# Shift of the per-batch projection slots in the cross-attention task timetable

A Trainium2 kernel in Tile, reviewed for correctness before it was run.

## The reference

~~~python
import numpy as np
import jax
import jax.numpy as jnp
def _softmax(x, axis=-1):
    return jax.nn.softmax(x, axis=axis)
def _gelu(x):
    return jax.nn.gelu(x, approximate=True)
def _silu(x):
    return jax.nn.silu(x)
def _sigmoid(x):
    return jax.nn.sigmoid(x)
def _layernorm(x, axis=-1, eps=1e-05):
    m = jnp.mean(x, axis=axis, keepdims=True)
    v = jnp.var(x, axis=axis, keepdims=True)
    return (x - m) / jnp.sqrt(v + eps)
def _scatter_add(tgt, idx, src, axis=0):
    return tgt.at[idx].add(src)
def _segment_sum(src, seg, n):
    return jax.ops.segment_sum(src, seg, n)
kernel_name = 'mk_xattn_ffn_d1_seqx_r4_f78b94'
def setup_inputs(seed: int=0):
    np.random.seed(seed)
    _w = jnp.asarray
    def _rec_inputs():
        import jax
        import jax.numpy as jnp
        _rk = jax.random.key(seed)
        x = 7.22e-05 + 1 * jax.random.normal(jax.random.fold_in(_rk, 1), (4, 512, 256), jnp.float32)
        _lenS = 512 - jax.random.randint(jax.random.fold_in(_rk, 7), (4,), 0, max(1, 512 // 4) + 1, jnp.int32)
        _lenS2 = 1024 - jax.random.randint(jax.random.fold_in(_rk, 8), (4,), 0, max(1, 1024 // 4) + 1, jnp.int32)
        _ctx_1024P = jax.random.normal(jax.random.fold_in(_rk, 11), (4, 16, 256), jnp.float32)
        _ctx_1024c = jax.random.dirichlet(jax.random.fold_in(_rk, 511), 0.3 * jnp.ones((16,), jnp.float32), (4, 1024))
        _ctx_1024t = jnp.einsum('bsk,bkd->bsd', _ctx_1024c, _ctx_1024P)
        _ctx_1024t = _ctx_1024t * jax.lax.rsqrt(jnp.mean(jnp.square(_ctx_1024t)) + 1e-12) * 0.953939
        ctx_1024 = 4.13588e-05 + 0.999923 * (_ctx_1024t + 0.3 * jax.random.normal(jax.random.fold_in(_rk, 611), (4, 1024, 256), jnp.float32))
        _validS = jnp.arange(512)[None, :] < _lenS[:, None]
        _validS2 = jnp.arange(1024)[None, :] < _lenS2[:, None]
        _causal = jnp.tril(jnp.ones((512, 512), dtype=bool))
        mask_BxS2_ik0 = jnp.where(jnp.broadcast_to(_validS2[:, :], (4, 1024)), 0, 1).astype(jnp.int32)
        return (x, ctx_1024, mask_BxS2_ik0)
    x, ctx_1024, mask_BxS2_ik0 = _rec_inputs()
    def _L0_xattn_setup():
        import jax, jax.numpy as jnp
        import numpy as np
        B, S, D, H = (4, 512, 256, 16)
        DK = D // H
        def _rope(x):
            s, d = (x.shape[-2], x.shape[-1])
            inv_freq = 1.0 / 10000.0 ** (jnp.arange(0, d, 2, dtype=jnp.float32) / d)
            angles = jnp.arange(s, dtype=jnp.float32)[:, None] * inv_freq[None, :]
            ang = jnp.repeat(angles, 2, axis=-1)
            cos, sin = (jnp.cos(ang), jnp.sin(ang))
            xp = x.reshape(*x.shape[:-1], d // 2, 2)
            rot = jnp.stack((-xp[..., 1], xp[..., 0]), axis=-1).reshape(x.shape)
            return x * cos + rot * sin
        key = jax.random.key(seed)
        ks = jax.random.split(key, 8)
        scale = 1.0 / np.sqrt(D)
        return {'q': jax.random.normal(ks[0], (B, S, D), dtype=jnp.float32), 'k': jax.random.normal(ks[1], (B, S, D), dtype=jnp.float32), 'v': jax.random.normal(ks[2], (B, S, D), dtype=jnp.float32), 'mask': jax.random.randint(ks[3], (B, S), 0, 2, dtype=jnp.int32), 'w_q': jax.random.normal(ks[4], (D, D), dtype=jnp.float32) * scale, 'w_k': jax.random.normal(ks[5], (D, D), dtype=jnp.float32) * scale, 'w_v': jax.random.normal(ks[6], (D, D), dtype=jnp.float32) * scale, 'w_o': jax.random.normal(ks[7], (D, D), dtype=jnp.float32) * scale}
    _L0_xattn_all = _L0_xattn_setup()
    _L0_xattn_in = {k: v for k, v in _L0_xattn_all.items() if k in ('w_q', 'w_k', 'w_v', 'w_o')}
    del _L0_xattn_all
    def _L0_ffn_setup():
        import jax, jax.numpy as jnp
        import numpy as np
        EPS = 1e-05
        NUM_HEADS = 16
        NUM_KV_HEADS = 4
        NUM_EXPERTS = 8
        TOP_K = 2
        def _layernorm(x, w, b):
            mu = jnp.mean(x, axis=-1, keepdims=True)
            var = jnp.mean((x - mu) ** 2, axis=-1, keepdims=True)
            return (x - mu) * jax.lax.rsqrt(var + EPS) * w + b
        key = jax.random.key(seed)
        ks = jax.random.split(key, 8)
        S, B, H = (256, 4, 256)
        F = 512
        hd = H // NUM_HEADS
        qkv_out = (NUM_HEADS + 2 * NUM_KV_HEADS) * hd
        w_scale = 0.02
        return {'hidden_states': jax.random.normal(ks[0], (S, B, H), jnp.float32), 'ln1_weight': jnp.ones((H,), jnp.float32), 'ln1_bias': jnp.zeros((H,), jnp.float32), 'ln2_weight': jnp.ones((H,), jnp.float32), 'ln2_bias': jnp.zeros((H,), jnp.float32), 'qkv_weight': jax.random.normal(ks[1], (qkv_out, H), jnp.float32) * w_scale, 'proj_weight': jax.random.normal(ks[2], (H, H), jnp.float32) * w_scale, 'router_weight': jax.random.normal(ks[3], (NUM_EXPERTS, H), jnp.float32) * w_scale, 'moe_w1': jax.random.normal(ks[4], (NUM_EXPERTS, H, F), jnp.float32) * w_scale, 'moe_w2': jax.random.normal(ks[5], (NUM_EXPERTS, F, H), jnp.float32) * w_scale}
    _L0_ffn_all = _L0_ffn_setup()
    _L0_ffn_in = {k: v for k, v in _L0_ffn_all.items() if k in ('ln1_weight', 'ln1_bias', 'ln2_weight', 'ln2_bias', 'qkv_weight', 'proj_weight', 'router_weight', 'moe_w1', 'moe_w2')}
    del _L0_ffn_all
    return {'x': x, 'ctx_1024': ctx_1024, 'mask_BxS2_ik0': mask_BxS2_ik0, 'L0_xattn_w_q': _L0_xattn_in['w_q'], 'L0_xattn_w_k': _L0_xattn_in['w_k'], 'L0_xattn_w_v': _L0_xattn_in['w_v'], 'L0_xattn_w_o': _L0_xattn_in['w_o'], 'L0_ffn_ln1_weight': _L0_ffn_in['ln1_weight'], 'L0_ffn_ln1_bias': _L0_ffn_in['ln1_bias'], 'L0_ffn_ln2_weight': _L0_ffn_in['ln2_weight'], 'L0_ffn_ln2_bias': _L0_ffn_in['ln2_bias'], 'L0_ffn_qkv_weight': _L0_ffn_in['qkv_weight'], 'L0_ffn_proj_weight': _L0_ffn_in['proj_weight'], 'L0_ffn_router_weight': _L0_ffn_in['router_weight'], 'L0_ffn_moe_w1': _L0_ffn_in['moe_w1'], 'L0_ffn_moe_w2': _L0_ffn_in['moe_w2']}
def reference(x, ctx_1024, mask_BxS2_ik0, L0_xattn_w_q, L0_xattn_w_k, L0_xattn_w_v, L0_xattn_w_o, L0_ffn_ln1_weight, L0_ffn_ln1_bias, L0_ffn_ln2_weight, L0_ffn_ln2_bias, L0_ffn_qkv_weight, L0_ffn_proj_weight, L0_ffn_router_weight, L0_ffn_moe_w1, L0_ffn_moe_w2):
    import jax
    import jax.numpy as jnp
    def _L0_xattn_ref(q, k, v, mask, w_q, w_k, w_v, w_o):
        import jax, jax.numpy as jnp
        import numpy as np
        B, S, D, H = (4, 512, 256, 16)
        DK = D // H
        def _rope(x):
            s, d = (x.shape[-2], x.shape[-1])
            inv_freq = 1.0 / 10000.0 ** (jnp.arange(0, d, 2, dtype=jnp.float32) / d)
            angles = jnp.arange(s, dtype=jnp.float32)[:, None] * inv_freq[None, :]
            ang = jnp.repeat(angles, 2, axis=-1)
            cos, sin = (jnp.cos(ang), jnp.sin(ang))
            xp = x.reshape(*x.shape[:-1], d // 2, 2)
            rot = jnp.stack((-xp[..., 1], xp[..., 0]), axis=-1).reshape(x.shape)
            return x * cos + rot * sin
        def split_heads(x):
            b, s, _ = x.shape
            return x.reshape(b, s, H, DK).transpose(0, 2, 1, 3)
        query = split_heads(q @ w_q.T)
        key_ = split_heads(k @ w_k.T)
        value = split_heads(v @ w_v.T)
        query = _rope(query)
        key_ = _rope(key_)
        scores = jnp.einsum('bhqd,bhkd->bhqk', query, key_) / np.sqrt(DK)
        scores = jnp.where(mask[:, None, None, :] == 0, -10000.0, scores)
        attn = jax.nn.softmax(scores, axis=-1)
        x = jnp.einsum('bhqk,bhkd->bhqd', attn, value)
        x = x.transpose(0, 2, 1, 3).reshape(q.shape[0], -1, H * DK)
        return x @ w_o.T
    def _L0_ffn_ref(hidden_states, ln1_weight, ln1_bias, ln2_weight, ln2_bias, qkv_weight, proj_weight, router_weight, moe_w1, moe_w2):
        import jax, jax.numpy as jnp
        import numpy as np
        EPS = 1e-05
        NUM_HEADS = 16
        NUM_KV_HEADS = 4
        NUM_EXPERTS = 8
        TOP_K = 2
        def _layernorm(x, w, b):
            mu = jnp.mean(x, axis=-1, keepdims=True)
            var = jnp.mean((x - mu) ** 2, axis=-1, keepdims=True)
            return (x - mu) * jax.lax.rsqrt(var + EPS) * w + b
        S, B, H = hidden_states.shape
        hd = H // NUM_HEADS
        rep = NUM_HEADS // NUM_KV_HEADS
        scale = 1.0 / hd ** 0.5
        ln1_out = _layernorm(hidden_states, ln1_weight, ln1_bias)
        qkv = jnp.einsum('sbh,oh->sbo', ln1_out, qkv_weight)
        q = qkv[..., :NUM_HEADS * hd].reshape(S, B, NUM_HEADS, hd)
        k = qkv[..., NUM_HEADS * hd:(NUM_HEADS + NUM_KV_HEADS) * hd].reshape(S, B, NUM_KV_HEADS, hd)
        v = qkv[..., (NUM_HEADS + NUM_KV_HEADS) * hd:].reshape(S, B, NUM_KV_HEADS, hd)
        k = jnp.repeat(k, rep, axis=2)
        v = jnp.repeat(v, rep, axis=2)
        scores = jnp.einsum('sbhd,tbhd->bhst', q, k) * scale
        causal = jnp.tril(jnp.ones((S, S), bool))
        scores = jnp.where(causal, scores, jnp.finfo(scores.dtype).min)
        probs = jax.nn.softmax(scores, axis=-1)
        attn = jnp.einsum('bhst,tbhd->sbhd', probs, v).reshape(S, B, H)
        proj_out = jnp.einsum('sbh,oh->sbo', attn, proj_weight)
        hidden_after_attn = hidden_states + proj_out
        ln2_out = _layernorm(hidden_after_attn, ln2_weight, ln2_bias)
        x = ln2_out.reshape(-1, H)
        logits = jnp.einsum('th,eh->te', x, router_weight)
        gate = jax.nn.softmax(logits, axis=-1)
        top_probs, top_idx = jax.lax.top_k(gate, TOP_K)
        h_mid = jax.nn.gelu(jnp.einsum('th,ehf->etf', x, moe_w1))
        expert_out = jnp.einsum('etf,efh->eth', h_mid, moe_w2)
        e_ids = jnp.arange(NUM_EXPERTS)[:, None, None]
        weights = jnp.sum(jnp.where(top_idx[None] == e_ids, top_probs[None], 0.0), axis=-1)
        moe_out = jnp.einsum('eth,et->th', expert_out, weights).reshape(S, B, H)
        return hidden_after_attn + moe_out
    x = x + _L0_xattn_ref(_layernorm(x, axis=-1), ctx_1024, ctx_1024, mask_BxS2_ik0, L0_xattn_w_q, L0_xattn_w_k, L0_xattn_w_v, L0_xattn_w_o)
    x = x + _L0_ffn_ref(_layernorm(x, axis=-1), L0_ffn_ln1_weight, L0_ffn_ln1_bias, L0_ffn_ln2_weight, L0_ffn_ln2_bias, L0_ffn_qkv_weight, L0_ffn_proj_weight, L0_ffn_router_weight, L0_ffn_moe_w1, L0_ffn_moe_w2)
    return x
_drawn_inputs = setup_inputs
def setup_inputs(seed=0):
    import zlib
    import numpy as np
    out = dict(_drawn_inputs(seed))
    spreads = {'L0_ffn_ln1_weight': (1.0, 0.6),
     'L0_ffn_ln1_bias': (0.0, 0.8),
     'L0_ffn_ln2_weight': (1.0, 0.6),
     'L0_ffn_ln2_bias': (0.0, 0.8)}
    factors = {'L0_ffn_router_weight': 6.762, 'L0_ffn_moe_w1': 6.035, 'L0_ffn_moe_w2': 5.846}
    for name, (base, spread) in spreads.items():
        noise = np.random.default_rng([zlib.crc32(name.encode()), seed]).standard_normal(out[name].shape)
        drawn = base * np.exp(spread * noise) if base else spread * noise
        out[name] = jnp.asarray(drawn.astype(out[name].dtype))
    for name, factor in factors.items():
        out[name] = (out[name] * factor).astype(out[name].dtype)
    return out
~~~

## The kernel before

This version read memory that it had not written, or went out of bounds:

~~~text
RuntimeError: Attempt to read data for sbuf tensor mv_155 (id: 23) accessed memory that's uninitialized
~~~

~~~python
from contextlib import ExitStack
import concourse.bass as bass
import concourse.tile as tile
from concourse import mybir
from concourse._compat import with_exitstack
F32 = mybir.dt.float32
I32 = mybir.dt.int32
AF = mybir.ActivationFunctionType
ALU = mybir.AluOpType
AX = mybir.AxisListType
PSUM = bass.MemoryType.PSUM
P = 128
B, S, SK, D = 4, 512, 1024, 256
H, DK, KVH, REP = 16, 16, 4, 4
E, F = 8, 512
NQT = S // P
NKC = SK // P
NC = H // 4
KC = D // P
EPS = 1e-5
SCALE = 0.25
MASKED = -40000.0
LOWEST = -3.0e38
AHEAD = 10
COMPUTE = {
    mybir.EngineType.PE,
    mybir.EngineType.Activation,
    mybir.EngineType.DVE,
    mybir.EngineType.Pool,
}
C_ROPE = 0
C_FOLD = C_ROPE + SK
C_ID = C_FOLD + P
C_DEN = C_ID + P
C_SPREAD = C_DEN + NC * H
C_KROWS = C_SPREAD + NC * P
C_QROW = C_KROWS + P
C_MAXROW = C_QROW + P
C_RANK = C_MAXROW + P
C_END = C_RANK + E
def _step(gens):
    for g in list(gens):
        if next(g, StopIteration) is StopIteration:
            gens.remove(g)
def _finish(gens):
    while gens:
        _step(gens)
@with_exitstack
def kernel_body(
    ctx: ExitStack,
    tc: tile.TileContext,
    x: bass.AP,
    ctxT: bass.AP,
    mask: bass.AP,
    wq: bass.AP,
    wk: bass.AP,
    wv: bass.AP,
    wo: bass.AP,
    ln1_w: bass.AP,
    ln1_b: bass.AP,
    ln2_w: bass.AP,
    ln2_b: bass.AP,
    qkv_w: bass.AP,
    proj_w: bass.AP,
    router_w: bass.AP,
    moe_w1: bass.AP,
    moe_w2: bass.AP,
    consts: bass.AP,
    out: bass.AP,
):
    nc = tc.nc
    cpool = ctx.enter_context(tc.tile_pool(name="cpool", bufs=1))
    cst = cpool.tile([P, C_END], F32, name="cst")
    nc.sync.dma_start(out=cst, in_=consts)
    rope = cst[:, C_ROPE : C_ROPE + SK]
    ident = cst[:, C_ID : C_ID + P]
    rank = cst[:, C_RANK : C_RANK + E]
    eps = cpool.tile([P, 1], F32, name="eps")
    nc.gpsimd.memset(eps, EPS)
    xt = cpool.tile([P, B, NQT, D], F32, name="xt")
    def layer_norm(pool, dst, src, n, tag):
        st = pool.tile([P, n, 6], F32, tag=f"st{tag}", name=f"st{tag}")
        mv = pool.tile([P, n, 2], F32, tag=f"mv{tag}", name=f"mv{tag}")
        rs = pool.tile([P, n], F32, tag=f"rs{tag}", name=f"rs{tag}")
        for i in range(n):
            nc.vector.bn_stats(st[:, i, :], src(i))
            nc.vector.bn_aggr(mv[:, i, :], st[:, i, :])
        nc.scalar.activation(rs, mv[:, :, 1], AF.Sqrt, bias=eps)
        nc.vector.reciprocal(rs, rs)
        for i in range(n):
            nc.vector.tensor_scalar(
                dst(i), src(i), mv[:, i, 0:1], rs[:, i : i + 1], ALU.subtract, ALU.mult
            )
    with ExitStack() as actx:
        wpool = actx.enter_context(tc.tile_pool(name="aw", bufs=1))
        p1 = actx.enter_context(tc.tile_pool(name="a1", bufs=1))
        p2 = actx.enter_context(tc.tile_pool(name="a2", bufs=2))
        p3 = actx.enter_context(tc.tile_pool(name="a3", bufs=3))
        psw = actx.enter_context(tc.tile_pool(name="apsw", bufs=4, space=PSUM))
        pss = actx.enter_context(tc.tile_pool(name="apss", bufs=3, space=PSUM))
        pso = actx.enter_context(tc.tile_pool(name="apso", bufs=1, space=PSUM))
        actx.enter_context(tc.manual_schedule(engines=COMPUTE))
        def work(name):
            return psw.tile([P, 512], F32, tag="w", name=name)
        ctx_sb = {}
        def load_ctx(b):
            ctx_sb[b] = p1.tile([P, KC, SK], F32, tag="ctx", name=f"ctx{b}")
            for h in range(2):
                cols = slice(h * 512, (h + 1) * 512)
                nc.sync.dma_start(
                    out=ctx_sb[b][:, :, cols],
                    in_=ctxT[b].rearrange("(c p) s -> p c s", p=P)[:, :, cols],
                )
        wkp_sb = wpool.tile([P, KC, NC, P], F32, name="wkp_sb")
        wqp_sb = wpool.tile([P, KC, NC, P], F32, name="wqp_sb")
        wkv_sb = wpool.tile([P, KC, 2 * D], F32, name="wkv_sb")
        wo_sb = wpool.tile([P, KC, D], F32, name="wo_sb")
        mask_sb = wpool.tile([B * NKC, P], I32, name="mask_sb")
        nc.scalar.dma_start(out=wkp_sb, in_=wk.rearrange("(c p) g m -> p c g m", p=P))
        nc.scalar.dma_start(
            out=wkv_sb[:, :, D : 2 * D], in_=wv.rearrange("(c p) m -> p c m", p=P)
        )
        nc.scalar.dma_start(out=mask_sb, in_=mask.rearrange("b (k p) -> (b k) p", p=P))
        nc.scalar.dma_start(out=wqp_sb, in_=wq.rearrange("(c p) g m -> p c g m", p=P))
        load_ctx(0)
        for b in range(B):
            nc.sync.dma_start(out=xt[:, b], in_=x[b].rearrange("(t p) d -> p t d", p=P))
        for h in range(H):
            c, r = divmod(DK * h, P)
            g, j = divmod(h, 4)
            nc.sync.dma_start(
                out=wo_sb[r : r + DK, c, :], in_=wo[g, 32 * j : 32 * j + DK, :]
            )
        for c in range(KC):
            nc.gpsimd.tensor_copy(
                wkv_sb[:, c, 0:D].rearrange("p (h d) -> p h d", d=DK),
                wkp_sb[:, c].rearrange("p g (j s d) -> p (g j) s d", s=2, d=DK)[:, :, 0, :],
            )
        kaug = wpool.tile([P, 2, NKC, H, 2 * DK], F32, name="kaug")
        vaug = wpool.tile([P, 2, NKC, H, 2 * DK], F32, name="vaug")
        qaug = wpool.tile([P, 2, NQT, H, 2 * DK], F32, name="qaug")
        for s in range(2):
            nc.gpsimd.memset(kaug[:, s, :, :, DK:], 0.0)
            nc.gpsimd.memset(kaug[:, s, :, :, DK : DK + 1], 1.0)
            nc.gpsimd.memset(qaug[:, s, :, :, DK:], 0.0)
            nc.gpsimd.memset(qaug[:, s, :, :, DK + 1 : DK + 2], 1.0)
            nc.gpsimd.memset(vaug[:, s, :, :, DK:], 1.0)
        fac = wpool.tile([P, NKC, 2 * DK], F32, name="fac")
        ps = work("psfac")
        for h in range(2):
            for i in range(4):
                kc = 4 * h + i
                nc.tensor.transpose(
                    ps[:, i * P : (i + 1) * P], rope[:, kc * P : (kc + 1) * P], ident
                )
            nc.vector.tensor_copy(
                fac[:, 4 * h : 4 * h + 4, :],
                ps.rearrange("p (i m) -> p i m", m=P)[:, :, 0 : 2 * DK],
            )
            ps = work("psfac2") if h == 0 else ps
        keep = wpool.tile([B * NKC, P], F32, name="keep")
        nc.vector.tensor_scalar(keep, mask_sb, 0.0, None, ALU.not_equal)
        ps = work("psmask")
        nc.tensor.transpose(ps[:, 0 : B * NKC], keep, ident[0 : B * NKC, 0 : B * NKC])
        kept = wpool.tile([P, B * NKC], F32, name="kept")
        nc.vector.tensor_copy(kept, ps[:, 0 : B * NKC])
        lost = wpool.tile([P, B * NKC], F32, name="lost")
        nc.vector.tensor_scalar(lost, kept, 0.0, MASKED, ALU.is_equal, ALU.mult)
        st = wpool.tile([P, B * NQT, 6], F32, name="st")
        mv = wpool.tile([P, B * NQT, 2], F32, name="mv")
        rs = wpool.tile([P, B * NQT], F32, name="rs")
        def statistics(b):
            for i in range(b * NQT, (b + 1) * NQT):
                nc.vector.bn_stats(st[:, i, :], xt[:, b, i % NQT, :])
                nc.vector.bn_aggr(mv[:, i, :], st[:, i, :])
        def roots(b0, b1):
            r = rs[:, b0 * NQT : b1 * NQT]
            nc.scalar.activation(r, mv[:, b0 * NQT : b1 * NQT, 1], AF.Sqrt, bias=eps)
            nc.vector.reciprocal(r, r)
        def rotate(engine, dst, src, f, name):
            a = p2.tile([P, H, DK], F32, tag="ra", name=f"ra{name}")
            r = p2.tile([P, H, DK], F32, tag="rb", name=f"rb{name}")
            def over(x):
                return x.unsqueeze(1).to_broadcast([P, H, x.shape[-1]])
            engine.tensor_tensor(a, src, over(f[:, 0:DK]), ALU.mult)
            for i in range(2):
                engine.tensor_tensor(
                    r[:, :, i::2],
                    src[:, :, 1 - i :: 2],
                    over(f[:, DK + i : 2 * DK : 2]),
                    ALU.mult,
                )
            engine.tensor_tensor(dst, a, r, ALU.add)
        kfac, xnT, on, onT = {}, {}, {}, {}
        def mask_batch(b):
            kfac[b] = p2.tile([P, NKC, 2 * DK], F32, tag="kfac", name=f"kfac{b}")
            keys = slice(b * NKC, (b + 1) * NKC)
            nc.gpsimd.tensor_tensor(
                kfac[b],
                fac,
                kept[:, keys].unsqueeze(2).to_broadcast([P, NKC, 2 * DK]),
                ALU.mult,
            )
            nc.gpsimd.tensor_copy(
                kaug[:, b % 2, :, :, DK + 1],
                lost[:, keys].unsqueeze(2).to_broadcast([P, NKC, H]),
            )
        def project_kv(b, kc):
            if kc == 0:
                mask_batch(b)
            ps = work(f"pskv{b}_{kc}")
            for c in range(KC):
                nc.tensor.matmul(
                    ps,
                    ctx_sb[b][:, c, kc * P : (kc + 1) * P],
                    wkv_sb[:, c, :],
                    start=(c == 0),
                    stop=(c == KC - 1),
                )
            ks = p2.tile([P, H, DK], F32, tag="ks", name=f"ks{b}_{kc}")
            nc.scalar.copy(ks, ps[:, 0:D].rearrange("p (h d) -> p h d", d=DK))
            nc.scalar.copy(
                vaug[:, b % 2, kc, :, 0:DK], ps[:, D:].rearrange("p (h d) -> p h d", d=DK)
            )
            engine = nc.vector if b == 0 and kc % 3 else nc.gpsimd
            rotate(engine, kaug[:, b % 2, kc, :, 0:DK], ks, kfac[b][:, kc, :], f"k{b}_{kc}")
            if kc == NKC - 1 and b + 1 < B:
                load_ctx(b + 1)
        def normalize_x(b):
            xn = p1.tile([P, NQT, D], F32, tag="xn", name=f"xn{b}")
            for t in range(NQT):
                i = b * NQT + t
                nc.gpsimd.tensor_scalar(
                    xn[:, t, :],
                    xt[:, b, t, :],
                    mv[:, i, 0:1],
                    rs[:, i : i + 1],
                    ALU.subtract,
                    ALU.mult,
                )
            xnT[b] = p1.tile([P, KC, S], F32, tag="xnT", name=f"xnT{b}")
            return xn
        xn_of = {}
        def transpose_x(b, c):
            if c == 0:
                xn_of[b] = normalize_x(b)
            ps = work(f"psx{b}_{c}")
            for t in range(NQT):
                nc.tensor.transpose(
                    ps[:, t * P : (t + 1) * P], xn_of[b][:, t, c * P : (c + 1) * P], ident
                )
            nc.scalar.copy(xnT[b][:, c, :], ps)
        def project_q(b, half):
            if half == 0:
                nc.gpsimd.memset(qaug[:, b % 2, :, :, DK : DK + 1], 0.0)
            ps = work(f"psq{b}_{half}")
            for i in range(2):
                t = 2 * half + i
                for c in range(KC):
                    nc.tensor.matmul(
                        ps[:, i * D : (i + 1) * D],
                        xnT[b][:, c, t * P : (t + 1) * P],
                        wqp_sb[:, c].rearrange("p g (j s d) -> p (g j) s d", s=2, d=DK)[:, :, 0, :],
                        start=(c == 0),
                        stop=(c == KC - 1),
                    )
            qs = p1.tile([P, 2, H, DK], F32, tag="qs", name=f"qs{b}_{half}")
            nc.scalar.copy(
                qs.rearrange("p i h d -> p (i h d)"), ps
            )
            for i in range(2):
                t = 2 * half + i
                engine = nc.vector if b == 0 and i else nc.gpsimd
                rotate(engine, qaug[:, b % 2, t, :, 0:DK], qs[:, i], fac[:, t, :], f"q{b}_{t}")
        kT, q1, q2, mx, av, oraw = {}, {}, {}, {}, {}, {}
        def columns(aug, b, i, g):
            return aug[:, b % 2, i, 4 * g : 4 * g + 4, :].rearrange("p j d -> p (j d)")
        def transpose_k(m, h):
            b, g = divmod(m, NC)
            if h == 0:
                kT[m] = p3.tile([P, SK], F32, tag="kT", name=f"kT{m}")
            ps = work(f"psk{m}_{h}")
            for i in range(4):
                nc.tensor.transpose(
                    ps[:, i * P : (i + 1) * P], columns(kaug, b, 4 * h + i, g), ident
                )
            nc.scalar.copy(kT[m][:, h * 512 : (h + 1) * 512], ps)
        def transpose_q(m, with_maximum):
            b, g = divmod(m, NC)
            name = f"q{1 + with_maximum}_{m}"
            q = p2.tile([P, S], F32, tag=f"q{1 + with_maximum}", name=name)
            ps = work(f"ps{name}")
            for t in range(NQT):
                nc.tensor.transpose(
                    ps[:, t * P : (t + 1) * P], columns(qaug, b, t, g), ident
                )
            if with_maximum:
                nc.vector.tensor_copy(q, ps)
            else:
                nc.scalar.copy(q, ps)
            (q2 if with_maximum else q1)[m] = q
        def maximum(m, c, j):
            t, h = divmod(c, 2)
            if c == 0 and m not in mx:
                mx[m] = p2.tile([P, NQT, 4, 2], F32, tag="mx", name=f"mx{m}")
            rows = slice(32 * j, 32 * j + 32)
            ps = work(f"psm{m}_{c}_{j}")
            nc.tensor.matmul(
                ps,
                q1[m][rows, t * P : (t + 1) * P],
                kT[m][rows, h * 512 : (h + 1) * 512],
                start=True,
                stop=True,
            )
            nc.vector.tensor_reduce(mx[m][:, t, j, h : h + 1], ps, AX.X, ALU.max)
        def maxima_done(m):
            b, g = divmod(m, NC)
            nc.vector.tensor_reduce(
                qaug[:, b % 2, :, 4 * g : 4 * g + 4, DK], mx[m], AX.X, ALU.max, negate=True
            )
        ex = {}
        def numerators(m, kc, j):
            rows = slice(32 * j, 32 * j + 32)
            ps = pss.tile([P, 512], F32, tag="s", name=f"pss{m}_{kc}_{j}")
            nc.tensor.matmul(
                ps,
                kT[m][rows, kc * P : (kc + 1) * P],
                q2[m][rows, :],
                start=True,
                stop=True,
            )
            ex[m, kc, j] = p2.tile([P, S], F32, tag="ex", name=f"ex{m}_{kc}_{j}", bufs=10)
            nc.scalar.activation(ex[m, kc, j], ps, AF.Exp, scale=SCALE)
        def products(m, kc):
            b, g = divmod(m, NC)
            if kc == 0:
                av[m] = pso.tile([P, S], F32, tag="av", name=f"av{m}")
            for j in range(4):
                nc.tensor.matmul(
                    av[m][32 * j : 32 * j + 32, :],
                    vaug[:, b % 2, kc, 4 * g + j, :],
                    ex.pop((m, kc, j)),
                    start=(kc == 0),
                    stop=(kc == NKC - 1),
                )
            if kc == NKC - 1:
                oraw[m] = p2.tile([P, S], F32, tag="oraw", name=f"oraw{m}")
                nc.scalar.copy(oraw[m], av[m])
        def divide(m):
            b, g = divmod(m, NC)
            if g == 0:
                on[b] = p2.tile([P, NQT, D], F32, tag="on", name=f"on{b}")
            ps = work(f"psd{m}")
            for t in range(NQT):
                nc.tensor.transpose(
                    ps[:, t * P : (t + 1) * P], oraw[m][:, t * P : (t + 1) * P], ident
                )
            o = ps.rearrange("p (t j d) -> p t j d", t=NQT, d=2 * DK)
            rec = p2.tile([P, NQT, 4], F32, tag="rec", name=f"rec{m}")
            nc.vector.reciprocal(rec, o[:, :, :, DK])
            nc.vector.tensor_tensor(
                on[b][:, :, 4 * g * DK : 4 * (g + 1) * DK].rearrange(
                    "p t (j d) -> p t j d", d=DK
                ),
                o[:, :, :, 0:DK],
                rec.unsqueeze(3).to_broadcast([P, NQT, 4, DK]),
                ALU.mult,
            )
        def transpose_o(b, c):
            if c == 0:
                onT[b] = p1.tile([P, KC, S], F32, tag="onT", name=f"onT{b}")
            ps = work(f"pso{b}_{c}")
            for t in range(NQT):
                nc.tensor.transpose(
                    ps[:, t * P : (t + 1) * P], on[b][:, t, c * P : (c + 1) * P], ident
                )
            nc.scalar.copy(onT[b][:, c, :], ps)
        def project_o(b, half):
            ps = work(f"psp{b}_{half}")
            for i in range(2):
                t = 2 * half + i
                for c in range(KC):
                    nc.tensor.matmul(
                        ps[:, i * D : (i + 1) * D],
                        onT[b][:, c, t * P : (t + 1) * P],
                        wo_sb[:, c, :],
                        start=(c == 0),
                        stop=(c == KC - 1),
                    )
            rows = xt[:, b, 2 * half : 2 * half + 2, :].rearrange("p t d -> p (t d)")
            nc.vector.tensor_tensor(rows, ps, rows, ALU.add)
        M = B * NC
        tasks = {}
        def at(step, f, *args):
            tasks.setdefault(step, []).append((f, args))
        for m in range(M):
            at(8 * m - AHEAD - 4, transpose_k, m, 0)
            at(8 * m - AHEAD - 3, transpose_k, m, 1)
            at(8 * m - AHEAD - 2, transpose_q, m, False)
            at(8 * m - 2, transpose_q, m, True)
            at(8 * m + 9, divide, m)
        for b in range(B):
            slots = [T for T in range(32 * b - 46, 32 * b - 14) if T % 8 in (0, 5, 7)]
            parts = [(transpose_x, b, c) for c in range(KC)]
            parts += [(project_kv, b, kc) for kc in range(NKC)]
            parts += [(project_q, b, half) for half in range(2)]
            for T, part in zip(slots, parts):
                at(T, *part)
            at(32 * b + 42, transpose_o, b, 0)
            at(32 * b + 43, transpose_o, b, 1)
            at(32 * b + 44, project_o, b, 0)
            at(32 * b + 46, project_o, b, 1)
        statistics(0)
        roots(0, 1)
        early = []
        for T in sorted(T for T in tasks if T < -AHEAD):
            early += tasks.pop(T)
        early.sort(key=lambda task: task[0] is not project_kv)
        for f, args in early:
            f(*args)
        for b in range(1, B):
            statistics(b)
        roots(1, B)
        for T in range(-AHEAD, max(tasks) + 1):
            n, kc = divmod(T, 8)
            m, c = divmod(T + AHEAD, 8)
            for a, j in ((0, 1), (2, 3), (1, 0), (3, 2)):
                if m < M:
                    maximum(m, c, a)
                if 0 <= n < M:
                    numerators(n, kc, j)
            if m < M and c == 7:
                maxima_done(m)
            if 0 <= T - 1 < 8 * M:
                products(*divmod(T - 1, 8))
            for f, args in tasks.pop(T, ()):
                f(*args)
    wpool = ctx.enter_context(tc.tile_pool(name="fw", bufs=1))
    p1 = ctx.enter_context(tc.tile_pool(name="f1", bufs=1))
    p2 = ctx.enter_context(tc.tile_pool(name="f2", bufs=2))
    ps1 = ctx.enter_context(tc.tile_pool(name="fps1", bufs=2, space=PSUM))
    psu = ctx.enter_context(tc.tile_pool(name="fpsu", bufs=2, space=PSUM))
    psd = ctx.enter_context(tc.tile_pool(name="fpsd", bufs=2, space=PSUM))
    qkv_sb = wpool.tile([P, KC, 384], F32, name="qkv_sb")
    proj_sb = wpool.tile([P, KC, D], F32, name="proj_sb")
    router_sb = wpool.tile([P, KC, E], F32, name="router_sb")
    ln_sb = wpool.tile([P, 4, KC], F32, name="ln_sb")
    nc.sync.dma_start(out=qkv_sb, in_=qkv_w.rearrange("(c p) m -> p c m", p=P))
    for i, v in enumerate((ln1_w, ln1_b, ln2_w, ln2_b)):
        nc.scalar.dma_start(out=ln_sb[:, i, :], in_=v.rearrange("(c p) -> p c", p=P))
    nc.sync.dma_start(out=proj_sb, in_=proj_w.rearrange("(c p) m -> p c m", p=P))
    nc.scalar.dma_start(out=router_sb, in_=router_w.rearrange("(c p) m -> p c m", p=P))
    w1_sb, w2_sb = [], []
    for e in range(E):
        w1e = wpool.tile([P, KC, F], F32, name=f"w1_{e}")
        nc.sync.dma_start(out=w1e, in_=moe_w1[e].rearrange("(c p) f -> p c f", p=P))
        w2e = wpool.tile([P, F // P, D], F32, name=f"w2_{e}")
        nc.sync.dma_start(out=w2e, in_=moe_w2[e].rearrange("(c p) d -> p c d", p=P))
        w1_sb.append(w1e)
        w2_sb.append(w2e)
    xT, gates, acc = {}, {}, {}
    def transposed(dst, src, name, weight=None):
        for c in range(KC):
            ps = ps1.tile([P, 512], F32, tag="ps1", name=f"{name}_{c}")
            for b in range(B):
                nc.tensor.transpose(
                    ps[:, b * P : (b + 1) * P], src[:, b, c * P : (c + 1) * P], ident
                )
            if weight is None:
                nc.scalar.copy(dst[:, c, :], ps)
            else:
                nc.vector.tensor_scalar(
                    dst[:, c, :],
                    ps,
                    ln_sb[:, weight, c : c + 1],
                    ln_sb[:, weight + 1, c : c + 1],
                    ALU.mult,
                    ALU.add,
                )
    def before_experts(t):
        hid = p2.tile([P, B, D], F32, tag="hid", name=f"hid{t}")
        layer_norm(p2, lambda b: hid[:, b, :], lambda b: xt[:, b, t, :], B, "f")
        yield
        hn = p1.tile([P, B, D], F32, tag="hn", name=f"hn{t}")
        layer_norm(p2, lambda b: hn[:, b, :], lambda b: hid[:, b, :], B, "f")
        yield
        hT = p1.tile([P, KC, B * P], F32, tag="hT", name=f"hT{t}")
        transposed(hT, hn, f"psh{t}", 0)
        yield
        qkv = p2.tile([P, B, 384], F32, tag="qkv", name=f"qkv{t}")
        for b in range(B):
            ps = ps1.tile([P, 512], F32, tag="ps1", name=f"psq{t}_{b}")
            for c in range(KC):
                nc.tensor.matmul(
                    ps[:, :384],
                    hT[:, c, b * P : (b + 1) * P],
                    qkv_sb[:, c, :],
                    start=(c == 0),
                    stop=(c == KC - 1),
                )
            nc.scalar.copy(qkv[:, b, :], ps[:, :384])
        yield
        sc = p2.tile([P, B, B, H], F32, tag="sc", name=f"sc{t}")
        for i in range(B - 1):
            nc.gpsimd.memset(sc[:, i, i + 1 :, :], LOWEST)
        for i in range(B):
            pr = p2.tile([P, B, H, DK], F32, tag="pr", name=f"pr{t}_{i}")
            for j in range(i + 1):
                nc.gpsimd.tensor_tensor(
                    pr[:, j].rearrange("p (k r) d -> p k r d", r=REP),
                    qkv[:, i, 0:D].rearrange("p (k r d) -> p k r d", r=REP, d=DK),
                    qkv[:, j, D : D + KVH * DK]
                    .rearrange("p (k d) -> p k d", d=DK)
                    .unsqueeze(2)
                    .to_broadcast([P, KVH, REP, DK]),
                    ALU.mult,
                )
            nc.vector.tensor_reduce(sc[:, i, 0 : i + 1, :], pr[:, 0 : i + 1], AX.X, ALU.add)
            yield
        mx = p2.tile([P, B, H], F32, tag="fmx", name=f"fmx{t}")
        nc.vector.tensor_reduce(mx, sc.rearrange("p i j h -> p i h j"), AX.X, ALU.max)
        nc.vector.tensor_tensor(
            sc, sc, mx.unsqueeze(2).to_broadcast([P, B, B, H]), ALU.subtract
        )
        nc.scalar.activation(sc, sc, AF.Exp, scale=SCALE)
        sm = p2.tile([P, B, H], F32, tag="fsm", name=f"fsm{t}")
        nc.vector.tensor_reduce(sm, sc.rearrange("p i j h -> p i h j"), AX.X, ALU.add)
        nc.vector.reciprocal(sm, sm)
        nc.vector.tensor_tensor(
            sc, sc, sm.unsqueeze(2).to_broadcast([P, B, B, H]), ALU.mult
        )
        yield
        at = p1.tile([P, B, D], F32, tag="at", name=f"at{t}")
        for i in range(B):
            pr = p2.tile([P, B, H, DK], F32, tag="pr", name=f"pv{t}_{i}")
            for j in range(i + 1):
                nc.gpsimd.tensor_tensor(
                    pr[:, j].rearrange("p (k r) d -> p k r d", r=REP),
                    sc[:, i, j, :]
                    .rearrange("p (k r) -> p k r", r=REP)
                    .unsqueeze(3)
                    .to_broadcast([P, KVH, REP, DK]),
                    qkv[:, j, D + KVH * DK :]
                    .rearrange("p (k d) -> p k d", d=DK)
                    .unsqueeze(2)
                    .to_broadcast([P, KVH, REP, DK]),
                    ALU.mult,
                )
            nc.vector.tensor_reduce(
                at[:, i, :],
                pr[:, 0 : i + 1].rearrange("p j h d -> p (h d) j"),
                AX.X,
                ALU.add,
            )
            yield
        aT = p1.tile([P, KC, B * P], F32, tag="aT", name=f"aT{t}")
        transposed(aT, at, f"psa{t}")
        yield
        for b in range(B):
            ps = ps1.tile([P, 512], F32, tag="ps1", name=f"psp{t}_{b}")
            for c in range(KC):
                nc.tensor.matmul(
                    ps[:, :D],
                    aT[:, c, b * P : (b + 1) * P],
                    proj_sb[:, c, :],
                    start=(c == 0),
                    stop=(c == KC - 1),
                )
            nc.vector.tensor_tensor(hid[:, b, :], ps[:, :D], hid[:, b, :], ALU.add)
        yield
        acc[t] = p2.tile([P, B, D], F32, tag="acc", name=f"acc{t}")
        nc.gpsimd.tensor_tensor(acc[t], xt[:, :, t, :], hid, ALU.add)
        hn = p1.tile([P, B, D], F32, tag="hn", name=f"hm{t}")
        layer_norm(p2, lambda b: hn[:, b, :], lambda b: hid[:, b, :], B, "f")
        yield
        xT[t] = p2.tile([P, KC, B * P], F32, tag="xT", name=f"xT{t}")
        transposed(xT[t], hn, f"psx{t}", 2)
        yield
        lg = p2.tile([P, B, E], F32, tag="lg", name=f"lg{t}")
        ps = ps1.tile([P, 512], F32, tag="ps1", name=f"psl{t}")
        for b in range(B):
            for c in range(KC):
                nc.tensor.matmul(
                    ps[:, b * E : (b + 1) * E],
                    xT[t][:, c, b * P : (b + 1) * P],
                    router_sb[:, c, :],
                    start=(c == 0),
                    stop=(c == KC - 1),
                )
        nc.vector.tensor_copy(lg.rearrange("p b e -> p (b e)"), ps[:, : B * E])
        one = [P, B, 1]
        full = [P, B, E]
        m = p2.tile(one, F32, tag="m", name=f"m{t}")
        nc.vector.tensor_reduce(m, lg, AX.X, ALU.max)
        nc.vector.tensor_tensor(lg, lg, m.to_broadcast(full), ALU.subtract)
        nc.scalar.activation(lg, lg, AF.Exp)
        nc.vector.tensor_reduce(m, lg, AX.X, ALU.add)
        nc.vector.reciprocal(m, m)
        nc.vector.tensor_tensor(lg, lg, m.to_broadcast(full), ALU.mult)
        yield
        left = p2.tile(full, F32, tag="left", name=f"left{t}")
        cand = p2.tile(full, F32, tag="cand", name=f"cand{t}")
        ranks = rank.unsqueeze(1).to_broadcast(full)
        def largest(dst, src):
            nc.vector.tensor_reduce(m, src, AX.X, ALU.max)
            nc.vector.tensor_tensor(cand, src, m.to_broadcast(full), ALU.is_equal)
            nc.vector.tensor_tensor(cand, cand, ranks, ALU.mult)
            nc.vector.tensor_reduce(m, cand, AX.X, ALU.max)
            nc.vector.tensor_tensor(dst, cand, m.to_broadcast(full), ALU.is_equal)
        first = p2.tile(full, F32, tag="first", name=f"first{t}")
        second = p2.tile(full, F32, tag="second", name=f"second{t}")
        largest(first, lg)
        nc.vector.scalar_tensor_tensor(left, first, -2.0, lg, ALU.mult, ALU.add)
        largest(second, left)
        nc.vector.tensor_tensor(first, first, second, ALU.add)
        gates[t] = p2.tile(full, F32, tag="gates", name=f"gates{t}")
        nc.vector.tensor_tensor(gates[t], lg, first, ALU.mult)
    def experts(t, behind):
        def down(e, hm):
            for b in range(B):
                ps = psd.tile([P, D], F32, tag="psd", name=f"psd{t}_{e}_{b}")
                for f in range(F // P):
                    nc.tensor.matmul(
                        ps,
                        hm[:, f, b * P : (b + 1) * P],
                        w2_sb[e][:, f, :],
                        start=(f == 0),
                        stop=(f == F // P - 1),
                    )
                nc.vector.scalar_tensor_tensor(
                    acc[t][:, b, :],
                    ps,
                    gates[t][:, b, e : e + 1],
                    acc[t][:, b, :],
                    ALU.mult,
                    ALU.add,
                )
        last = None
        for e in range(E):
            hm = p2.tile([P, F // P, B * P], F32, tag="hm", name=f"hm{t}_{e}")
            for fp in range(F // P // 2):
                ps = psu.tile([P, 2, 512], F32, tag="psu", name=f"psu{t}_{e}_{fp}")
                for i in range(2):
                    f = 2 * fp + i
                    for c in range(KC):
                        nc.tensor.matmul(
                            ps[:, i, :],
                            w1_sb[e][:, c, f * P : (f + 1) * P],
                            xT[t][:, c, :],
                            start=(c == 0),
                            stop=(c == KC - 1),
                        )
                nc.scalar.activation(hm[:, 2 * fp : 2 * fp + 2, :], ps, AF.Gelu_apprx_tanh)
                _step(behind)
            if last is not None:
                down(*last)
            last = (e, hm)
            _step(behind)
        down(*last)
        nc.sync.dma_start(
            out=out[:, t * P : (t + 1) * P, :].rearrange("b p d -> p b d"), in_=acc[t]
        )
    behind = [before_experts(0)]
    _finish(behind)
    for t in range(NQT):
        if t + 1 < NQT:
            behind.append(before_experts(t + 1))
        experts(t, behind)
        _finish(behind)
def _constants():
    import numpy as np
    c = np.zeros((P, C_END), np.float32)
    inv_freq = (1.0 / 10000.0 ** (np.arange(0, DK, 2, dtype=np.float32) / np.float32(DK))).astype(np.float32)
    angles = np.arange(SK, dtype=np.float32)[:, None] * inv_freq[None, :]
    cos, sin = np.cos(angles).T, np.sin(angles).T
    c[:, C_ID : C_ID + P] = np.eye(P, dtype=np.float32)
    c[:, C_RANK : C_RANK + E] = np.arange(E, 0, -1)
    for j in range(4):
        for d in range(DK):
            a, r = 32 * j + d, 32 * j + DK + d
            c[a, C_ROPE : C_ROPE + SK] = cos[d // 2]
            c[r, C_ROPE : C_ROPE + SK] = sin[d // 2] if d % 2 else -sin[d // 2]
            c[a, C_FOLD + a] = c[r, C_FOLD + a] = 1.0
            for g in range(NC):
                c[4 * g + j, C_SPREAD + g * P + a] = 1.0
        for g in range(NC):
            c[32 * j + DK, C_DEN + g * H + 4 * g + j] = 1.0
        one, mask = 32 * j + DK, 32 * j + DK + 1
        c[0, C_KROWS + mask] = c[1, C_KROWS + one] = 1.0
        c[0, C_QROW + mask] = 1.0
        c[j, C_MAXROW + one] = 1.0
    return c
def _paired(w):
    import numpy as np
    v = w.reshape(NC, 4, DK // 2, 2, D)
    return np.ascontiguousarray(
        np.stack([v, v[:, :, :, ::-1]], 2).reshape(NC, P, D).transpose(2, 0, 1)
    )
def _laid_out(inputs):
    import numpy as np
    a = {k: np.asarray(v) for k, v in inputs.items()}
    wo = np.zeros((NC, 4, 2 * DK, D), np.float32)
    wo[:, :, :DK] = a["L0_xattn_w_o"].T.reshape(NC, 4, DK, D)
    return {
        "x": a["x"],
        "ctxT": a["ctx_1024"].transpose(0, 2, 1),
        "mask": a["mask_BxS2_ik0"],
        "wq": _paired(a["L0_xattn_w_q"]),
        "wk": _paired(a["L0_xattn_w_k"]),
        "wv": a["L0_xattn_w_v"].T,
        "wo": wo.reshape(NC, P, D),
        "ln1_w": a["L0_ffn_ln1_weight"],
        "ln1_b": a["L0_ffn_ln1_bias"],
        "ln2_w": a["L0_ffn_ln2_weight"],
        "ln2_b": a["L0_ffn_ln2_bias"],
        "qkv_w": a["L0_ffn_qkv_weight"].T,
        "proj_w": a["L0_ffn_proj_weight"].T,
        "router_w": a["L0_ffn_router_weight"].T,
        "moe_w1": a["L0_ffn_moe_w1"],
        "moe_w2": a["L0_ffn_moe_w2"],
        "consts": _constants(),
    }
def kernel(**inputs):
    import concourse.bacc as bacc
    import numpy as np
    from concourse.bass_utils import run_bass_kernel_spmd
    nc = bacc.Bacc("TRN2", target_bir_lowering=False, num_devices=1)
    arrays, args = {}, []
    for name, a in _laid_out(inputs).items():
        a = np.ascontiguousarray(a)
        arrays[f"in_{name}_dram"] = a
        args.append(
            nc.dram_tensor(
                f"in_{name}_dram", a.shape, mybir.dt.from_np(a.dtype), kind="ExternalInput"
            ).ap()
        )
    args.append(nc.dram_tensor("out_0_dram", (B, S, D), F32, kind="ExternalOutput").ap())
    with tile.TileContext(nc) as tc:
        kernel_body(tc, *args)
    r = run_bass_kernel_spmd(nc, [arrays], core_ids=[0])
    return r.results[0]["out_0_dram"]
~~~

## The change

The attention phase places transposes and projections on a timetable of steps, so that preparing batch b+1 fills gaps in the score work of batch b. In the earlier version the first preparation task of batch 1 landed at step -11, in the early group that is emitted before `statistics(1)`, so `normalize_x(1)` read `mv` before it was written. The slot window moves four steps later, to `range(32 * b - 42, 32 * b - 10)`. Batch 1 then starts at step -9, after all the statistics and `roots(1, B)`, while every task of batch 0 stays early.

~~~diff
--- before.py
+++ after.py
@@ -399,9 +399,9 @@
             at(8 * m - AHEAD - 2, transpose_q, m, False)
             at(8 * m - 2, transpose_q, m, True)
             at(8 * m + 9, divide, m)
         for b in range(B):
-            slots = [T for T in range(32 * b - 46, 32 * b - 14) if T % 8 in (0, 5, 7)]
+            slots = [T for T in range(32 * b - 42, 32 * b - 10) if T % 8 in (0, 5, 7)]
             parts = [(transpose_x, b, c) for c in range(KC)]
             parts += [(project_kv, b, kc) for kc in range(NKC)]
             parts += [(project_q, b, half) for half in range(2)]
             for T, part in zip(slots, parts):
~~~

## The check

The check is the build for the chip, then a run in the instruction-level simulator with its race detector on. The run must end, and the outputs must be finite and agree with the reference within bounds. The ways it can end:

A. it passes
B. a data race: two accesses to the same memory (SBUF, PSUM or DRAM) that nothing orders, a PSUM bank conflict among them
C. a semaphore race: a wait that different increments can meet, or an increment or clear that is not ordered with a wait and can change what the wait sees
D. deadlock or hang: instructions wait on each other for ever, whether the build finds the cycle, the simulator stops, or the run times out
E. NaN or inf turns up in an output or on the way
F. wrong values: finite, but they differ from the reference by more than the check allows
G. a read of memory that was never written or still holds another tile's data, or an access out of bounds
H. the build refuses the kernel: no space, an operand or instruction that the hardware rules do not allow, or a check of the builder such as low-precision accumulation
I. the chip stops the program with an error

## The review, before the run

Compute instructions in this phase keep emission order because of `tc.manual_schedule(engines=COMPUTE)`. The timetable is therefore the order in which each engine issues them. Tile orders a read behind a write only if the read comes after the write in emission order.

**Slots, relative to 32b.** Over -42..-11 with `T % 8 in (0, 5, 7)` the slots are -41, -40, -35, -33, -32, -27, -25, -24, -19, -17, -16, -11. That is 12 slots for 12 parts, so `zip` drops nothing.
- `transpose_x` takes -41 and -40.
- `project_kv` 0..7 takes -35 through -17.
- `project_q(b, 0)` takes -16 and `project_q(b, 1)` takes -11.

**The old fault.** Batch 1 starts at 32-41 = -9, which is not below `-AHEAD` = -10. `statistics(1..3)` and `roots(1, B)` are emitted first, so the `mv` and `rs` reads are closed.

**Deadline of the keys.** `transpose_k(4b, 0)` is at 32b-14 and the last `project_kv` at 32b-17. This is safe, and in the early group `project_kv` is sorted to the front anyway.

**Deadline of the queries.** `at(8 * m - AHEAD - 2, transpose_q, m, False)` with m = 4b gives 32b-12. It loops over all four `t` and reads `columns(qaug, b, t, g)`, the full 32 columns of four heads. Columns 0:DK of t = 2 and 3 are written only by the `rotate` calls of `project_q(b, 1)`, now at 32b-11, one step after the reader. In the old window the two `project_q` calls sat at -17 and -16, before it.

For batch 0 both tasks are early. The sort on `task[0] is not project_kv` is stable, so the remaining order is:
- `transpose_x` twice
- `project_q(0,0)`
- `transpose_k(0,0)`
- `transpose_k(0,1)`
- `transpose_q(0,False)`
- `project_q(0,1)`

The initial memsets of `qaug` cover only `DK:`, and `project_q(0,0)` writes t = 0 and 1. The TensorE transpose for t = 2 therefore reads 16 columns per head that nothing has written. The tile already has its slot from the memsets, so the build has no reason to object. Tile sees the later `rotate` as a write after a read and makes it wait, which fixes the wrong order in place. The simulator should refuse the read, as it did for `mv`.

Batch 1 repeats the fault on slot 1. Batches 2 and 3 would read the queries of b-2. There only `q1` is stale, and it feeds just the softmax shift, so the damage could be small, but batch 0 stops the run first.

**Buffers used again.**
- `xnT` (one buffer): last read by `project_q(b,1)` at 32b-11, next written at 32b-9. Safe.
- `ctx` (one buffer): reloaded after `project_kv(b,7)`, and its next reader is at 32b-3. Safe.
- `vaug` slot (b+1)%2: `project_kv(b+1, 0)` is at 32b-3. The last product of m = 4b-1 with kc = 0 is at 32b-7, and later kc keep their distance. Safe.
- `kaug`: the last transpose of the slot's old batch is at 32b-21. Safe.
- `qaug`: the old slot is last transposed at 32b-10, and `project_q(b+1,0)` writes at 32b+16. Safe.

**PSUM.** Pools of 4 + 3 + 1 banks fill the eight, unchanged. Each `work` tile is evacuated inside its own task, so no slot cycle appears.

**Build, operands, numerics.** No shape, dtype or engine changed, and the earlier version already built and ran into the simulator. The FFN phase is untouched.

The least trusted place is the last slot of each batch against `transpose_q(4b, False)`.

Chances: A 3%, B 1%, C 0.5%, D 1%, E 4%, F 2%, G 87%, H 1%, I 0.5%.

Forecast: G.

## The result

The version produced NaN or inf.

~~~text
NonfiniteError: psq1_0_321 has 16384 nan elements, 25%
~~~

## The repair

A later version passed the same check. Against the failing version:

~~~diff
--- before.py
+++ after.py
@@ -287,7 +287,7 @@
             nc.scalar.copy(kT[m][:, h * 512 : (h + 1) * 512], ps)
         def transpose_q(m, with_maximum):
             b, g = divmod(m, NC)
-            name = f"q{1 + with_maximum}_{m}"
+            name = f"qt{1 + with_maximum}_{m}"
             q = p2.tile([P, S], F32, tag=f"q{1 + with_maximum}", name=name)
             ps = work(f"ps{name}")
             for t in range(NQT):
@@ -400,7 +400,7 @@
             at(8 * m - 2, transpose_q, m, True)
             at(8 * m + 9, divide, m)
         for b in range(B):
-            slots = [T for T in range(32 * b - 42, 32 * b - 10) if T % 8 in (0, 5, 7)]
+            slots = [T for T in range(32 * b - 42, 32 * b - 15) if T % 8 in (0, 1, 5, 7)]
             parts = [(transpose_x, b, c) for c in range(KC)]
             parts += [(project_kv, b, kc) for kc in range(NKC)]
             parts += [(project_q, b, half) for half in range(2)]
~~~

## Which parts matter

Each of these was run through the same check:

- only the part of the repair at lines 290 to 290 (from `name = f"q{1 + with_maximum}_{m}"`) of the failing version: produced NaN or inf ("NonfiniteError: psqt1_0_321 has 16384 nan elements, 25%")
- only the part of the repair at lines 403 to 403 (from `slots = [T for T in range(32 * b - 42, 32 * b - 10) if T % 8 in (0, 5,`) of the failing version: passed the check

## Why

**The fault.** The window `range(32 * b - 42, 32 * b - 10)` with residues (0, 5, 7) gives twelve slots. The last, 32b-11, goes to `project_q(b, 1)`. The reader is `at(8 * m - AHEAD - 2, transpose_q, m, False)`, which for m = 4b stands at 32b-12, one step earlier. `project_q(b, 1)` is what fills columns 0:DK of `qaug` for t = 2 and 3, through `rotate`. `transpose_q` reads all four t and all 32 columns of each head.

For batch 0 both tasks are below -AHEAD and land in `early`. The sort there is stable and only moves `project_kv` to the front. The emitted order ends:
- `project_q(0, 0)`
- `transpose_k(0, 0)` and `transpose_k(0, 1)`
- `transpose_q(0, False)`
- `project_q(0, 1)`

Before that transpose, only memsets of columns DK and up (the initial ones and the one of column DK in `project_q(0, 0)`) have touched t = 2 and 3. The `rotate` is emitted after that transpose, and Tile makes it wait as a write after a read, so the later `rotate` cannot help.

**The count.** The unwritten columns were NaN in the simulator. A transpose turns each column into one output partition. Four heads with 16 unwritten columns each make 64 partitions, and t = 2 and 3 cover 256 of the 512 free positions. 64 × 256 = 16384 elements, and the tile holds 128 × 512 = 65536, so the share is 25%. This is exactly the message.

**Which tile.** The name `psq1_0` is made three times: by `work(f"ps{name}")` in `transpose_q(0, False)`, by `work(f"psq{b}_{half}")` in `project_q(1, 0)`, and by `name=f"psq{t}_{b}"` in `before_experts(1)`. The run with only the rename reports `psqt1_0_321` with the same count. That fixes it as the tile of `transpose_q`.

**The repair.** The slot line alone passes. `range(32 * b - 42, 32 * b - 15)` with residues (0, 1, 5, 7) gives fourteen slots: -41, -40, -39, -35, -33, -32, -31, -27, -25, -24, -23, -19, -17, -16 relative to 32b. The twelve parts use the first twelve. `project_q(b, 0)` is at 32b-23 and `project_q(b, 1)` at 32b-19, both before 32b-12. Batch 1 still begins at -9, after `statistics` and `roots(1, B)`.

This cures the fault, because the producer now precedes the reader in the emitted order.

With this window the added residue 1 is needed. With the earlier end and the old residues there are eleven slots, and `zip` would drop `project_q(b, 1)` without a word (not run).

The rename at line 290 has nothing to do with the fault. Alone it still fails, and the slot line passes without it.

**Not settled.** The earlier version's unwritten read of `mv` raised a `RuntimeError`, while this one let NaN through to a PSUM tile. The `mv` operand was wholly unwritten, and the `qaug` operand was half written. That may be the difference, but no run shows it. The messages show nothing of the same misorder in batches 1 to 3.

## On a chip

By the code the order is wrong on a chip too: `q1` for query tiles t = 2 and 3 of the first head group of each batch would be built from leftover SBUF bytes, or in batches 2 and 3 from the queries of batch b-2. `q1` feeds only the softmax shift, so the shift may cancel in the division or may drive `Exp` to overflow or to a zero denominator. This rests on the code; no chip run is shown.

## The review in hindsight

The review found the cause: it set `project_q(b, 1)` at 32b-11 against `transpose_q(4b, False)` at 32b-12, and listed the early order of batch 0 correctly. It then chose another letter, G, with 4% on E.

The step that went wrong is "The simulator should refuse the read, as it did for `mv`." It assumed that every unwritten read is refused in the same way. The two reads differ. `mv[:, i, 0:1]` for a batch without statistics is unwritten throughout. The 128 columns that `columns(qaug, b, t, g)` hands to the transpose mix memset columns with unwritten ones. In both reads the unwritten bytes belonged to the tile itself, not to an earlier tile.

That the reader here is a TensorE transpose, while `mv` is read by `tensor_scalar`, was visible in the code and called for a real share on E, where NaN fill passes through the transpose into PSUM. It did not decide the letter before the run. Carrying the review's own figure of 16 unwritten columns per head one step further would have given 64 partitions by 256 columns of NaN, the 25% the tool reported.

## What to carry to other kernels

When a window of a hand-made timetable is moved, check both ends: the first task against what it reads, and the last task against the earliest reader of what it writes. Moving this one later cured its front end and broke its back end. Where slots are paired with parts by `zip`, count both lists, since a short slot list loses tasks silently. An unwritten read by a TensorE transpose may surface as NaN in the result instead of a refused access, so an unwritten read can arrive under either message.
